# A change to a kernel

A Trainium2 kernel in raw Bass. Each change is traced through the code before it is run; then its result is given, and at the end why.

## The inputs

From the reference program:

~~~python
kernel_name = 'mk_metaformer_d1_conv_nchw256_r4_e692e5'
~~~

The reference program's inputs, by name, type and shape:

~~~text
x: float32 [16, 64, 32, 32]
L0_conv_w1: float32 [64, 64, 2, 3]
L0_conv_gamma1: float32 [64]
L0_conv_beta1: float32 [64]
L0_conv_mean1: float32 [64]
L0_conv_var1: float32 [64]
L0_conv_w2: float32 [64, 64, 2, 3]
L0_conv_gamma2: float32 [64]
L0_conv_beta2: float32 [64]
L0_conv_mean2: float32 [64]
L0_conv_var2: float32 [64]
L0_ffn_gate_w: float32 [64, 16]
L0_ffn_gate_b: float32 [16]
L0_ffn_w1: float32 [16, 64, 128]
L0_ffn_w2: float32 [16, 64, 128]
L0_ffn_w3: float32 [16, 128, 64]
~~~

## The kernel

This version passes the check below. Parts that the changes do not touch are left out, as marked.

~~~python
from contextlib import ExitStack
import concourse.bass as bass
from concourse import mybir
ALU = mybir.AluOpType
ACT = mybir.ActivationFunctionType
AX = mybir.AxisListType
F32 = mybir.dt.float32
F32R = mybir.dt.float32r
BF16 = mybir.dt.bfloat16
F16 = mybir.dt.float16
U32 = mybir.dt.uint32
I32 = mybir.dt.int32
P = 128
# ... lines 14 to 19 left out
LINES = 20
PER_LINE = 4
def times(a, b):
    if a == 0 or b == 0:
        return 0
    return (0, 1, 2, 3)[1 + (a - 1 + b - 1) % 3]
def expert_on(line, place):
# ... lines 27 to 33 stand in the diff
    B, C, H, W = x.shape
    E, D, HID = ffn_w1.shape
    _, _, KH, KW = w1.shape
    HW = H * W
    PAIRS = B // 2
    CW = 512
    CH = HW // CW
    ROWS = CW // W
    TPC = CW // P
    TILES = 2 * CH * TPC
    TOKENS = B * HW
    PAGES = TOKENS // P + LINES - 1
    BY = 4
    GROUPS = -(-PAGES // BY)
    STRIDE = 2 * D
    PAYLOADS = 4
    LOADS = 8
# ... lines 51 to 57 left out
    pages = nc.dram_tensor("pages", [GROUPS * BY * P, ROW], F32, kind="Internal").ap()
    results = nc.dram_tensor("results", [TOKENS, D], F32, kind="Internal").ap()
    with ExitStack() as ctx:
        def sb(name, shape, dt):
            return ctx.enter_context(nc.sbuf_tensor(name, shape, dt))
        def bank(name, cols=CW):
            return ctx.enter_context(nc.psum_tensor(name, [P, cols], F32))
        def sem(name):
            return ctx.enter_context(nc.semaphore(name))
# ... lines 67 to 86 left out
        rank_int = sb("rank_int", [P, E], I32)
        place_int = sb("place_int", [P, 1], I32)
        place_bits = sb("place_bits", [P, 8], I32)
        place = sb("place", [P, 8], F32)
        counted = sb("counted", [P, 8], I32)
        counted_f = sb("counted_f", [P, 8], F32)
# ... lines 93 to 99 stand in the diff
        up_w = sb("up_w", [P, E, 2, HID], F32R)
        down_raw = sb("down_raw", [P, E, D], F32)
        down_w = sb("down_w", [P, E, STRIDE], F16)
        blank = up_w[:, :, :, :].rearrange("p e m h -> p (e m h)").bitcast(F32)[:, 0:37 * ROW]
        blank = blank.rearrange("p (r w) -> p r w", w=ROW)
# ... lines 105 to 108 left out
        scales = sb("scales", [P, 2], F32)
# ... lines 110 to 117 left out
        rstd = sb("rstd", [P, 2, TILES], F32)
# ... lines 119 to 134 left out
        chosen = sb("chosen", [P, TILES, E], BF16)
        by_x = sb("by_x", [P, TILES, PER_LINE], F32)
        sided = sb("sided", [P, TILES, PER_LINE], F32)
        chosen_t = sb("chosen_t", [P, 2, P], BF16)
# ... lines 139 to 147 stand in the diff
        payload = [sb(f"payload{i}", [P, TILES, ROW], F32) for i in range(PAYLOADS)]
        filled_int = sb("filled_int", [P, LINES], I32)
        left_int = sb("left_int", [P, LINES], I32)
        left_b = sb("left_b", [P, LINES], BF16)
# ... lines 152 to 158 stand in the diff
        back = sb("back", [P, LINES], F32)
        base_old = sb("base_old", [P, LINES], F32)
        page_in = [sb(f"page_in{i}", [P, BY, D + ROW], F32) for i in range(LOADS)]
        xs_hi = [sb(f"xs_hi{i}", [P, CW], F32R) for i in range(2)]
# ... lines 163 to 174 left out
        turn = [bank(f"turn{i}") for i in range(2)]
# ... lines 176 to 182 left out
        count_ps = lines[:, 0:TILES * LINES].rearrange("p (t l) -> p t l", l=LINES)
        rank_ps = lines[:, 0:(TILES + 1) * LINES].rearrange("p (t l) -> p t l", l=LINES)
        table_link = sem("table_link")
        bn_in, gate_in, conv_in, down_in = sem("bn_in"), sem("gate_in"), sem("conv_in"), sem("down_in")
        up_in = [sem(f"up_in{m}") for m in range(2)]
        x_loaded = [sem(f"x_loaded{i}") for i in range(2)]
        blanked = sem("blanked")
# ... lines 190 to 196 stand in the diff
        guessed = [sem(f"guessed{n}") for n in range(2)]
        refined = [sem(f"refined{n}") for n in range(2)]
        weights_placed = sem("weights_placed")
        widened, norm_ready, x_ln_ready = sem("widened"), sem("norm_ready"), sem("x_ln_ready")
        conv1_ready, relu1_ready, conv1_read = sem("conv1_ready"), sem("relu1_ready"), sem("conv1_read")
        conv2_ready, conv2_read, relu_ready, x2_ready = sem("conv2_ready"), sem("conv2_read"), sem("relu_ready"), sem("x2_ready")
        centered2, squared2, copied2 = sem("centered2"), sem("squared2"), sem("copied2")
        var2_ready, var2_read, rstd2_ready = sem("var2_ready"), sem("var2_read"), sem("rstd2_ready")
        turned_ready, channels_ready = sem("turned_ready"), sem("channels_ready")
        gate_ready, gate_read, route_link = sem("gate_ready"), sem("gate_read"), sem("route_link")
        gap_ready, gap_done = sem("gap_ready"), sem("gap_done")
        chosen_ready, chosen_turned, chosen_read = sem("chosen_ready"), sem("chosen_turned"), sem("chosen_read")
        counts_ready, hot_ready, ranks_ready, slots_ready = sem("counts_ready"), sem("hot_ready"), sem("ranks_ready"), sem("slots_ready")
        scattered = [sem(f"scattered{i}") for i in range(PAYLOADS)]
        page_loaded = [sem(f"page_loaded{i}") for i in range(LOADS)]
        rows_turned, xs_hi_ready, xs_ready = sem("rows_turned"), sem("xs_hi_ready"), sem("xs_ready")
        up_ready, silu_done, hidden_done = sem("up_ready"), sem("silu_done"), sem("hidden_done")
        scaled_done = sem("scaled_done")
        hidden_turned, hi_done, lo_done = sem("hidden_turned"), sem("hi_done"), sem("lo_done")
        down_done, low_read, result_ready = sem("down_done"), sem("low_read"), sem("result_ready")
        returned = [sem(f"returned{i}") for i in range(LOADS)]
        result_loaded = [sem(f"result_loaded{q}") for q in range(PAIRS)]
# ... lines 219 to 227 stand in the diff
        def pages_of(g):
            return min(BY, PAGES - BY * g)
        def groups_of_pair(q):
            return -(-(TILES * (q + 1) + LINES - 1) // BY)
        EARLY = PAIRS - 2
        back_step = {TILES * q + 54 + 2 * c: (q, c) for q in range(EARLY) for c in range(CH)}
        last_down = {BY * g + pages_of(g) + LAG: g for g in range(GROUPS)}
        @block.sync
        def _(sp):
# ... lines 237 to 241 left out
            sp.dma_start(conv_raw[0:C, :], w1.rearrange("o c i j -> o (c i j)")).then_inc(conv_in, 16)
            sp.dma_start(conv_raw[C:P, :], w2.rearrange("o c i j -> o (c i j)")).then_inc(conv_in, 16)
            for i, v in enumerate((gamma1, beta1, mean1, var1, gamma2, beta2, mean2, var2)):
                sp.dma_start(bn_rows[i:i + 1, :], v.rearrange("(one c) -> one c", one=1)).then_inc(bn_in, 16)
            sp.wait_ge(pool_made, PM_GATE)
            for half in range(2):
                sp.dma_start(gate_mat[half * D:(half + 1) * D, half, :], gate_w).then_inc(gate_in, 16)
# ... lines 249 to 254 left out
            sp.dma_start(down_raw[:, :, :], ffn_w3.rearrange("e h d -> h e d")).then_inc(down_in, 16)
# ... lines 256 to 268 left out
            for g in range(GROUPS):
# ... lines 270 to 272 left out
                rows = pages[g * BY * P:(g * BY + n) * P, :].rearrange("(n p) w -> p n w", p=P)
# ... lines 274 to 290 left out
            for c in range(CH):
                half = slice(c * TILES // 2, (c + 1) * TILES // 2)
                sp.dma_start(result_in[(PAIRS - 1) % 2][:, half, :], result_rows(PAIRS - 1)[:, half, :])\
                    .then_inc(last_loaded[c], 16)
            for i in range(OUTS):
                sp.wait_ge(stored[i], sum(16 if q < EARLY else 16 * CH for q in range(i, PAIRS, OUTS)))
        @block.gpsimd
        def _(pool):
            pool.memset(ident[:, :], 0.0).then_inc(pool_made, 1)
            pool.memset(mean_mat[:, :], 0.0).then_inc(pool_made, 1)
            pool.wait_ge(pool_made, 2)
            pool.affine_select(out=ident[:, :], in_=ident[:, :], compare_op=ALU.not_equal, fill=1.0,
                               base=0, pattern=[[-1, P]], channel_multiplier=1).then_inc(pool_made, 1)
            for half in range(2):
                pool.wait_ge(pool_made, PM_IDENT + half)
                pool.memset(mean_mat[half * C:(half + 1) * C, half * C:(half + 1) * C], 1.0 / C)\
                    .then_inc(pool_made, 1)
            pool.wait_ge(pool_made, 5)
            pool.memset(mean_col[:, :], 0.0).then_inc(pool_made, 1)
            pool.memset(minus_half[:, :], -0.5).then_inc(pool_made, 1)
            pool.wait_ge(pool_made, 7)
            pool.memset(mean_col[0:C, 0:1], 1.0 / C).then_inc(pool_made, 1)
            pool.wait_ge(pool_made, 8)
            pool.memset(mean_col[C:P, 1:2], 1.0 / C).then_inc(pool_made, 1)
            pool.wait_ge(pool_made, 9)
            pool.memset(gate_mat[:, :, :], 0.0).then_inc(pool_made, 1)
            pool.iota(rank_int[:, :], [[-1, E]], base=E, channel_multiplier=0).then_inc(pool_made, 1)
            pool.wait_ge(pool_made, PM_GATE)
            pool.iota(place_int[:, :], [[0, 1]], base=0, channel_multiplier=1).then_inc(pool_made, 1)
            pool.iota(counted[:, :], [[1, 8]], base=0, channel_multiplier=0).then_inc(pool_made, 1)
            pool.iota(token_int[:, :], [[1, TILES]], base=0, channel_multiplier=TILES).then_inc(pool_made, 1)
            pool.memset(upper[:, :], 1.0).then_inc(pool_made, 1)
# ... lines 323 to 336 stand in the diff
                        out=pages, out_offset=bass.IndirectOffsetOnAxis(ap=slot_int[q % PAYLOADS][:, t:t + 1], axis=0),
                        in_=payload[q % PAYLOADS][:, t, :], in_offset=None)\
                        .then_inc(scattered[q % PAYLOADS], 16)
            for q in range(PAIRS):
                scatter(q)
            for n in range(PAGES):
# ... lines 343 to 345 left out
                pool.indirect_dma_start(
# ... lines 347 to 349 left out
                    bounds_check=TOKENS - 1, oob_is_err=False).then_inc(returned[g % LOADS], 16)
        @block.scalar
        def _(act):
            act.preload_act_table_set("natural_log_exp_and_others")
            act.wait_ge(dve_made, 1)
            act.activation(warm[:, 1:2], warm[:, 0:1], ACT.Copy).then_inc(signed, 1)
# ... lines 356 to 380 left out
            def root(n, q):
# ... lines 382 to 388 left out
                act.activation(guess[:, n, :], log_var[:, n, :], ACT.Exp, scale=-0.5).then_inc(guessed[n], 1)
            def wide(c, q):
# ... lines 391 to 393 left out
                half = TILES // 2
                act.activation(rstd_wide[:, c * half:(c + 1) * half, :],
                               rstd[:, 0, c * half:(c + 1) * half].unsqueeze(2).to_broadcast([P, half, C]), ACT.Copy)\
                    .then_inc(widened, 1)
# ... lines 398 to 415 left out
                    if q == PAIRS - 1:
                        act.wait_ge(var2_ready, q)
                act.activation(sq[:, cols(c)], cen[c], ACT.Square).then_inc(squared2, 1)
            def copy2(c, q):
# ... lines 420 to 425 stand in the diff
                    act.wait_ge(weights_placed, q)
                act.activation(gap_tanh[:, :], gap[:, :], ACT.Tanh, scale=0.5).then_inc(gap_done, 1)
            def chosen_copy(q):
                act.wait_ge(chosen_turned, q + 1)
                if q:
                    act.wait_ge(counts_ready, q)
                act.activation(chosen_t[:, :, :].rearrange("p a n -> p (a n)"), chosen_ps, ACT.Square)\
                    .then_inc(chosen_read, 1)
            def make_hi(m):
                if m == 0:
# ... lines 436 to 446 stand in the diff
                if 0 <= b < PAIRS:
                    for c in range(CH):
                        square2(c, b)
# ... lines 450 to 458 left out
                if a < PAIRS:
                    for c in range(CH):
                        sign(c, a)
                    for c in range(CH):
# ... lines 463 to 468 stand in the diff
                    for c in range(CH):
                        relu(c, s)
                if a < PAIRS:
# ... lines 472 to 478 left out
            def rows_high(g):
                act.wait_ge(rows_turned, g + 1)
                if g >= 2:
                    act.wait_ge(up_ready, BY * (g - 1))
                width = pages_of(g) * P
                act.activation(xs_hi[g % 2][:, 0:width], small[:, 0:width], ACT.Copy).then_inc(xs_hi_ready, 1)
            def silu(n):
# ... lines 486 to 492 left out
                for j in range(SCALED):
                    last = act.activation(scaled[n % 2][:, j * HID:(j + 1) * HID],
                                          up[n % 2][:, (2 * j + 1) * HID:(2 * j + 2) * HID], ACT.Copy,
                                          scale=page_in[g % LOADS][:, k, D + AT_WEIGHT + j:D + AT_WEIGHT + j + 1])
                last.then_inc(scaled_done, 1)
# ... lines 498 to 524 left out
        def _(pe):
            def transpose_taps():
                pe.wait_ge(taps_signed, 2)
                turned_taps = turn[0][:, :].bitcast(BF16)
                for t in range(len(TAPS)):
                    last = pe.transpose(turned_taps[:, t * P:(t + 1) * P],
# ... lines 531 to 536 left out
            def center(c, q):
# ... lines 538 to 543 left out
                for half in range(2):
                    at = slice(c * CW + half * CW // 2, c * CW + (half + 1) * CW // 2)
                    last = pe.matmul(cen[c][:, half * CW // 2:(half + 1) * CW // 2], center_mat[:, :],
                                     x_in[q % 2][:, at], start=True, stop=True)
                last.then_inc(centered, 1)
            def center2(c, q):
# ... lines 550 to 553 left out
                for half in range(2):
                    at = slice(c * CW + half * CW // 2, c * CW + (half + 1) * CW // 2)
                    last = pe.matmul(cen[c][:, half * CW // 2:(half + 1) * CW // 2], center_mat[:, :],
                                     x2[:, q, at], start=True, stop=True)
                last.then_inc(centered2, 1)
            def conv(which, c, q):
# ... lines 560 to 567 left out
                for t, (i, j) in enumerate(TAPS):
                    last = pe.matmul(cv[c], conv_w[:, which, t, :],
# ... lines 570 to 572 left out
            def variance(n, q):
# ... lines 574 to 582 left out
                for j in range(TILES // 2):
                    last = pe.matmul(var_ps[n][:, 2 * j:2 * j + 2], sq[:, j * P:(j + 1) * P], mean_col[:, :],
                                     start=True, stop=True)
                last.then_inc((var_ready, var2_ready)[n], 1)
            def norm(c, q):
# ... lines 588 to 592 left out
                for t in range(TPC):
                    j = c * TPC + t
                    last = pe.transpose(turn[c][:, t * P:(t + 1) * P],
                                        rstd_wide[:, 2 * j:2 * j + 2, :].rearrange("p a c -> p (a c)"), ident[:, :])
                last.then_inc(norm_ready, 1)
            def turn_channels(c, q):
# ... lines 599 to 602 left out
                for t in range(TPC):
                    j = c * TPC + t
                    last = pe.transpose(turn[c][:, t * P:(t + 1) * P], xc2[:, j * P:(j + 1) * P], ident[:, :])
                last.then_inc(turned_ready, 1)
            def gate(q):
                pe.wait_ge(var2_read, q + 1)
                for j in range(TILES // 2):
                    last = pe.matmul(gate_ps[:, j * 2 * E:(j + 1) * 2 * E], xc2[:, j * P:(j + 1) * P],
                                     gate_mat[:, :, :].rearrange("p a e -> p (a e)"), start=True, stop=True)
                last.then_inc(gate_ready, 1)
            def turn_chosen(q):
# ... lines 614 to 616 left out
                for half in range(2):
                    last = pe.transpose(chosen_ps[:, half * P:(half + 1) * P],
# ... lines 619 to 621 left out
            def count(q):
                pe.wait_ge(chosen_read, q + 1)
                for half in range(2):
                    last = pe.matmul(lines[:, half * 8 * LINES:(half + 1) * 8 * LINES], chosen_t[:, half, :],
                                     incident[:, :, :].rearrange("p t l -> p (t l)"), start=True, stop=True)
                last.then_inc(counts_ready, 1)
            def rank(q):
# ... lines 629 to 632 left out
                for s in range(1, TILES + 1):
                    last = pe.matmul(rank_ps[:, s:TILES + 1, :], ones_b[:, :], line_hot[:, 0:TILES + 1 - s, :],
# ... lines 635 to 637 left out
            for t in range(PAIRS + 3):
# ... lines 639 to 666 left out
                if a < PAIRS:
                    if a == 0:
                        pe.wait_ge(pool_made, PM_GATE)
                        pe.wait_ge(dve_made, DM_TWICE + 1)
                        pe.wait_ge(weights_made, 1)
# ... lines 672 to 681 left out
            def turn_rows(g):
                pe.wait_ge(page_loaded[g % LOADS], 32 * (g // LOADS + 1))
                if g:
                    pe.wait_ge(xs_ready, g)
                for k in range(pages_of(g)):
# ... lines 687 to 697 stand in the diff
                if k == 0:
                    pe.wait_ge(xs_ready, g + 1)
                if n >= 2:
                    pe.wait_ge(hidden_done, n - 1)
                weights = up_w[:, :, :, :].rearrange("p e m h -> p (e m h)")
                for j, e in enumerate(experts):
# ... lines 704 to 706 left out
                    last = pe.matmul(target, xs_lo[g % 2][:, k * P:(k + 1) * P], weights[:, bass.ds(e * 2, 2 * HID)],
                                     start=False, stop=True)
                last.then_inc(up_ready, 1)
            def turn_hidden(n):
# ... lines 711 to 717 left out
                for j in range(PER_LINE):
                    last = pe.transpose(turn[n % 2][:, j * P:(j + 1) * P], hidden[n % 3][:, j * P:(j + 1) * P],
                                        ident[:, :])
                last.then_inc(hidden_turned, 1)
            def down_product(n, experts):
# ... lines 723 to 728 left out
                at = k * 2 * D
                for j, e in enumerate(experts):
                    pe.matmul(lines[:, at:at + 2 * D], hidden_hi[n % 3][:, j * P:(j + 1) * P],
                              weights[:, bass.ds(e, 2 * D)], start=(j == 0), stop=False, skip_group_check=True)
                    last = pe.matmul(lines[:, at:at + D], hidden_lo[n % 3][:, j * P:(j + 1) * P],
                                     weights[:, bass.ds(e, D)], start=False, stop=(j == PER_LINE - 1),
                                     skip_group_check=True)
                last.then_inc(down_done, 1)
            def turn_back(c, q, target):
                pe.wait_ge(result_loaded[q] if q < PAIRS - 1 else last_loaded[c], 16)
                for t in range(TPC):
                    j = c * TPC + t
                    last = pe.transpose(target[:, t * P:(t + 1) * P],
                                        result_in[q % 2][:, 2 * j:2 * j + 2, :].rearrange("p a d -> p (a d)"),
                                        ident[:, :])
                last.then_inc(back_ready, 1)
            pe.wait_ge(weights_made, WM_LARGEST)
            pe.wait_ge(channels_ready, CH * PAIRS)
            pe.transpose(turn[0][0:3, 0:P], largest[:, :], ident[:, :]).then_inc(reduced, 1)
# ... lines 748 to 753 stand in the diff
                if n < PAGES:
                    up_product(n, experts[n])
                if n % BY == 1 and n // BY + 1 < GROUPS:
                    turn_rows(n // BY + 1)
# ... lines 758 to 771 left out
        def _(dve):
# ... lines 773 to 775 left out
            dve.memset(blank[:, :, AT_TOKEN:AT_TOKEN + 1].bitcast(I32), NOWHERE).then_inc(tables_made, 1)
            dve.wait_ge(pool_made, PM_MEAN - 1)
            dve.tensor_copy(ident_b[:, :], ident[:, :]).then_inc(dve_made, 1)
            dve.tensor_tensor(center_mat[:, :], ident[:, :], mean_mat[:, :], ALU.subtract).then_inc(dve_made, 1)
# ... lines 780 to 783 left out
            dve.wait_ge(pool_made, PM_GATE)
            dve.tensor_copy(first_rank[:, :], rank_int[:, :]).then_inc(dve_made, 1)
            raw = bn_raw[:, :].rearrange("p (k v) -> p k v", k=2)
            def batch_norms(part):
# ... lines 788 to 792 left out
                if part == 1:
                    dve.wait_ge(bn_turned, 1)
                    dve.tensor_copy(bn_raw[:, :], turn[1][:, 0:8]).then_inc(dve_made, 1)
                    dve.wait_ge(dve_made, DM_TWICE + 1)
                    dve.tensor_scalar(bn_tmp[:, :, 0:1], raw[:, :, 3:4], EPS_BN, None, ALU.add).then_inc(dve_made, 1)
                    return
                dve.wait_ge(pool_made, PM_BN)
                dve.tensor_tensor(bn[:, :, 0:1], bn_tmp[:, :, 0:1], raw[:, :, 0:1], ALU.mult).then_inc(dve_made, 1)
                dve.wait_ge(dve_made, DM_EPS + 1)
                dve.tensor_tensor(bn_tmp[:, :, 1:2], raw[:, :, 2:3], bn[:, :, 0:1], ALU.mult).then_inc(dve_made, 1)
                dve.wait_ge(dve_made, DM_EPS + 2)
                dve.tensor_tensor(bn[:, :, 1:2], raw[:, :, 1:2], bn_tmp[:, :, 1:2], ALU.subtract).then_inc(dve_made, 1)
                dve.wait_ge(dve_made, DM_ALL)
            def place_taps():
# ... lines 807 to 810 left out
                for half in range(2):
                    rows = slice(half * C, (half + 1) * C)
                    for k in range(2):
                        last = dve.tensor_copy(conv_w[rows, k, :, rows], turned_taps[rows, :, k, :])
                last.then_inc(weights_made, 1)
            def make_tables():
                dve.wait_ge(pool_made, PM_TABLES)
                dve.tensor_copy(upper_b[:, :], upper[:, :])
                dve.memset(ones_b[:, :], 1.0)
                dve.memset(line_hot[:, TILES:TILES + 1, :], 0.0)
# ... lines 821 to 831 stand in the diff
                    .then_inc(tables_made, 1)
                dve.tensor_scalar(place_bits[:, 5:6], place_int[:, :], 4, None, ALU.logical_shift_right)\
                    .then_inc(tables_made, 1)
                dve.wait_ge(tables_made, 6)
# ... lines 836 to 839 left out
                dve.tensor_scalar(place[:, 2:3], place[:, 4:5], 3.0, None, ALU.is_equal).then_inc(tables_made, 1)
                dve.wait_ge(tables_made, 8)
                dve.tensor_reduce(place[:, 3:4], place[:, 0:3], AX.X, ALU.add).then_inc(tables_made, 1)
# ... lines 843 to 845 left out
            def more_tables():
                link = table_link
                y, one, two = place_bits[:, 0:1], place_bits[:, 4:5], place_bits[:, 6:7]
# ... lines 849 to 851 left out
                dve.tensor_tensor(place_bits[:, 3:4], place_bits[:, 2:3], one, ALU.bitwise_xor).then_inc(link, 1)
# ... lines 853 to 860 left out
                dve.tensor_tensor(on_tile[:, :], place[:, 5:6].to_broadcast([P, 8]), counted_f[:, :],
                                  ALU.is_equal).then_inc(link, 1)
# ... lines 863 to 866 left out
            def find_largest(m):
# ... lines 868 to 873 left out
                dve.tensor_reduce(largest[:, m:m + 1], source, AX.X, ALU.max, apply_absolute_value=True)\
                    .then_inc(weights_made, 1)
            def scale_weights():
                def then(ins, count):
                    ins.then_inc(weights_made, 1)
                    dve.wait_ge(weights_made, count)
                dve.wait_ge(reduced, 1)
                dve.tensor_reduce(largest_of[:, :], turn[0][0:3, 0:P], AX.X, ALU.max).then_inc(spread_ready, 1)
                dve.wait_ge(spread_ready, 1)
                dve.tensor_scalar(largest_on[:, :], ident[0:3, 0:3], largest_of[:, 0:1], None, ALU.mult)\
                    .then_inc(spread_ready, 1)
                dve.wait_ge(reduced, 2)
                then(dve.tensor_scalar(largest[:, :], turn[1][:, 0:3], LEAST_WEIGHT, None, ALU.max), 5)
                then(dve.tensor_tensor(largest[:, 1:2], largest[:, 0:1], largest[:, 1:2], ALU.mult), 6)
                then(dve.reciprocal(scales[:, :], largest[:, 1:3]), 7)
                then(dve.tensor_scalar(scales[:, 0:1], scales[:, 0:1], 2.0 ** 14 / D ** 2, None, ALU.mult), 8)
                then(dve.tensor_scalar(scales[:, 1:2], scales[:, 1:2], 2.0 ** 14, None, ALU.mult), 9)
                then(dve.tensor_scalar(scales[:, :].bitcast(U32), scales[:, :].bitcast(U32), EXPONENT_BITS, None,
# ... lines 892 to 910 stand in the diff
                links += 1
                ins.then_inc(route_link, 1)
            def settled(back=0):
                dve.wait_ge(route_link, links - back)
            def spread(a, n):
                return a.unsqueeze(2).to_broadcast([P, TILES, n])
            def x_norm(c, q):
                dve.wait_ge(norm_ready, CH * q + c + 1)
                dve.wait_ge(copied, CH * q + c + 1)
                dve.tensor_tensor(x_ln[:, cols(c)], turn[c][:, :], xc[:, cols(c)], ALU.mult).then_inc(x_ln_ready, 1)
            def conv2(c, q):
                dve.wait_ge(conv2_ready, CH * q + c + 1)
                dve.wait_ge(x_ln_ready, CH * q + c + 1)
                dve.scalar_tensor_tensor(out=bn_sum[:, cols(c)], in0=cv[c], scalar=bn[:, 1, 0:1],
                                         in1=x_ln[:, cols(c)], op0=ALU.mult, op1=ALU.add).then_inc(conv2_read, 1)
            def residual(c, q):
                dve.wait_ge(relu_ready, CH * q + c + 1)
                dve.tensor_tensor(x2[:, q, cols(c)], x_in[q % 2][:, cols(c)], bn_sum[:, cols(c)], ALU.add)\
# ... lines 929 to 936 stand in the diff
                dve.wait_ge(refined[n], q + 1)
                dve.scalar_tensor_tensor(out=slack[:, n, :], in0=var_ps[n], scalar=eps, in1=slack[:, n, :],
                                         op0=ALU.add, op1=ALU.mult).then_inc((var_read, var2_read)[n], 1)
# ... lines 940 to 955 stand in the diff
                then(dve.tensor_reduce(best[:, n, :], logits[:, :, :], AX.X, ALU.max))
                if n == 1:
                    settled()
                    dve.tensor_tensor(gap[:, :], best[:, 0, :], best[:, 1, :], ALU.subtract).then_inc(gap_ready, 1)
                settled()
                then(dve.tensor_tensor(match[:, :, :], logits[:, :, :], spread(best[:, n, :], E), ALU.is_equal))
                settled()
                then(dve.tensor_tensor(key[:, :, :], match[:, :, :], ranks(), ALU.mult))
                settled()
                then(dve.tensor_reduce(best[:, 2 + n, :], key[:, :, :], AX.X, ALU.max))
                settled()
                then(dve.tensor_tensor(pick[:, :, :], key[:, :, :], spread(best[:, 2 + n, :], E), ALU.is_equal))
                settled()
            def score(q):
                dve.wait_ge(gate_ready, q + 1)
                dve.tensor_tensor(logits[:, :, :], gate_ps.rearrange("p (t e) -> p t e", e=E),
                                  spread(rstd[:, 1, :], E), ALU.mult).then_inc(gate_read, 1)
                dve.wait_ge(gate_read, q + 1)
                then(dve.tensor_tensor(logits[:, :, :], logits[:, :, :],
                                       gate_bias[:, :].unsqueeze(1).to_broadcast([P, TILES, E]), ALU.add))
            def first_choice():
                settled()
# ... lines 978 to 980 left out
            def second_choice(q):
# ... lines 982 to 985 left out
                dve.tensor_tensor(chosen[:, :, :], pick1[:, :, :], pick2[:, :, :], ALU.subtract).then_inc(chosen_ready, 1)
# ... lines 987 to 991 left out
            def find_line(q):
                dve.wait_ge(counts_ready, q + 1)
                if q:
                    dve.wait_ge(ranks_ready, q)
                dve.tensor_scalar(line_hot[:, 0:TILES, :], count_ps, 1.5, None, ALU.is_ge).then_inc(hot_ready, 1)
            def line_parts(q):
# ... lines 998 to 1020 stand in the diff
                settled()
                dve.tensor_tensor(payload[q % PAYLOADS][:, :, AT_WEIGHT:AT_WEIGHT + PER_LINE], sided[:, :, :],
                                  by_x[:, :, :], ALU.mult).then_inc(weights_placed, 1)
            def paging(q):
                total = rank_ps[:, TILES, :]
# ... lines 1026 to 1030 left out
                settled()
                then(dve.tensor_tensor(full[:, :], filled_int[:, :], left_int[:, :], ALU.subtract))
                then(dve.tensor_scalar(now[:, :], left_int[:, :], 0.0, None, ALU.is_gt))
                settled()
                then(dve.tensor_tensor(added[:, :], now[:, :], was[:, :], ALU.subtract))
                settled()
# ... lines 1037 to 1050 stand in the diff
                settled()
                then(dve.scalar_tensor_tensor(out=base_old[:, :], in0=filled_int[:, :], scalar=float(P),
                                              in1=back[:, :], op0=ALU.is_lt, op1=ALU.mult))
                settled()
                then(dve.tensor_tensor(base_old[:, :], base_old[:, :], offset[:, :], ALU.add))
                settled()
                then(dve.tensor_tensor(base[:, :], base_old[:, :], full[:, :], ALU.add))
            def slots(q):
# ... lines 1059 to 1068 left out
                then(dve.tensor_tensor(rank_old[:, :, :], rank_old[:, :, :], line_hot[:, 0:TILES, :], ALU.mult))
                settled()
                then(dve.tensor_reduce(slot[:, :], rank_old[:, :, :], AX.X, ALU.add))
                then(dve.tensor_copy(left_b[:, :], left_int[:, :]))
                settled(1)
                if q >= PAYLOADS:
# ... lines 1075 to 1080 stand in the diff
            batch_norms(2)
            make_tables()
            more_tables()
            for t in range(PAIRS + 4):
# ... lines 1085 to 1089 left out
                if 0 <= r < PAIRS:
                    first_choice()
                if 0 <= b < PAIRS:
                    newton(1, b)
# ... lines 1094 to 1101 stand in the diff
                if 0 <= s < PAIRS:
                    for c in range(CH):
                        conv2(c, s)
                    for c in range(CH):
                        residual(c, s)
                if a < PAIRS:
                    newton(0, a)
                if 0 <= r < PAIRS:
                    find_line(r)
                    line_parts(r)
# ... lines 1112 to 1117 stand in the diff
            for m in range(3):
                make_low(m)
            def rows_low(g):
                width = pages_of(g) * P
                dve.wait_ge(xs_hi_ready, g + 1)
                dve.tensor_tensor(xs_lo[g % 2][:, 0:width], small[:, 0:width], xs_hi[g % 2][:, 0:width].bitcast(F32),
                                  ALU.subtract).then_inc(xs_ready, 1)
            def hide(n):
# ... lines 1126 to 1130 left out
                for j in range(SCALED, PER_LINE):
                    at = slice(j * HID, (j + 1) * HID)
# ... lines 1133 to 1137 left out
                dve.tensor_tensor(hidden[n % 3][:, 0:SCALED * HID], scaled[n % 2][:, 0:SCALED * HID],
                                  act_s[n % 2][:, 0:SCALED * HID], ALU.mult).then_inc(hidden_done, 1)
# ... lines 1140 to 1143 left out
            def add_halves(g):
                n = pages_of(g)
                dve.wait_ge(low_read, g + 1)
                if g >= LOADS:
                    dve.wait_ge(returned[g % LOADS], 16 * BY * (g // LOADS))
# ... lines 1149 to 1192 left out
~~~

## The check

Each version is built for the chip and then run in the instruction-level simulator with its race detector on. The run must end, and the outputs must be finite and agree with the reference within bounds. A version can fail by a data race, a semaphore race, a deadlock, NaN or inf, wrong values, a read of memory that it has not written, or a refusal by the build. The simulator fills memory that was never written with NaN and refuses most reads of bytes that still belong to an earlier tile.

## Change 1, to the kernel above

~~~diff
--- before.py
+++ after.py
@@ -27,7 +27,7 @@
     if line >= 16:
         return 4 * (line - 16) + place
     return 4 * place + (times(line // 4, place) ^ (line % 4))
-AT_OFFSET, AT_WEIGHT, AT_TOKEN, ROW = 64, 68, 72, 76
+AT_WEIGHT, AT_TOKEN, ROW = 64, 68, 72
 NOWHERE = 1 << 20
 def metaformer_kernel(nc, x, w1, gamma1, beta1, mean1, var1, w2, gamma2, beta2, mean2, var2,
                       gate_w, gate_b, ffn_w1, ffn_w2, ffn_w3, out):
@@ -93,7 +93,11 @@
         on_line = sb("on_line", [P, LINES], F32)
         on_tile = sb("on_tile", [P, 8], F32)
         incident = sb("incident", [P, 8, LINES], BF16)
-        codes = sb("codes", [P, LINES], F32)
+        expert_of = sb("expert_of", [P, PER_LINE, LINES], F32)
+        line_int = sb("line_int", [P, LINES], I32)
+        line_number = sb("line_number", [P, LINES], F32)
+        page_row_int = sb("page_row_int", [P, 2], I32)
+        page_row = sb("page_row", [P, 2], F32)
         token_int = sb("token_int", [P, TILES], I32)
         both_eps = sb("both_eps", [P, 2], F32)
         up_raw = sb("up_raw", [P, 2, E, HID], F32)
@@ -139,9 +143,6 @@
         by_y = sb("by_y", [P, TILES, PER_LINE], F32)
         line_hot = sb("line_hot", [P, TILES + 1, LINES], BF16)
         upright = sb("upright", [P, TILES], F32)
-        coded = sb("coded", [P, TILES, LINES], F32)
-        code = sb("code", [P, TILES], F32)
-        code_int = sb("code_int", [P, TILES], I32)
         rank_old = sb("rank_old", [P, TILES, LINES], F32)
         slot = sb("slot", [P, TILES], F32)
         slot_int = [sb(f"slot_int{i}", [P, TILES], U32) for i in range(PAYLOADS)]
@@ -152,7 +153,15 @@
         full = sb("full", [P, LINES], F32)
         begun = [sb(f"begun{i}", [P, LINES], F32) for i in range(2)]
         added = sb("added", [P, LINES], F32)
-        summed = sb("summed", [P, 1 + LINES], F32)
+        opened = sb("opened", [P, PAIRS, 1 + LINES], F32)
+        reached = sb("reached", [P, 2, PAIRS * (1 + LINES)], F32)
+        total_reached = sb("total_reached", [P, 2], F32)
+        pairs_behind = sb("pairs_behind", [P, 2], F32)
+        line_of = sb("line_of", [P, 2], F32)
+        on_page = sb("on_page", [P, 2, LINES], F32)
+        expert_on_page = sb("expert_on_page", [P, 2, PER_LINE, LINES], F32)
+        roster_f = sb("roster_f", [P, 2, PER_LINE], F32)
+        roster = sb("roster", [P, 2, PER_LINE], I32)
         all_one = sb("all_one", [P, LINES], F32)
         offset = sb("offset", [P, LINES], F32)
         base = sb("base", [P, LINES], F32)
@@ -190,7 +199,7 @@
         pool_made, dve_made, tables_made = sem("pool_made"), sem("dve_made"), sem("tables_made")
         taps_signed, taps_turned, bn_turned = sem("taps_signed"), sem("taps_turned"), sem("bn_turned")
         weights_made, hi_made, lo_made, reduced = sem("weights_made"), sem("hi_made"), sem("lo_made"), sem("reduced")
-        spread_ready = sem("spread_ready")
+        spread_ready, roster_made, experts_set = sem("spread_ready"), sem("roster_made"), sem("experts_set")
         centered, signed, squared, copied = sem("centered"), sem("signed"), sem("squared"), sem("copied")
         var_ready, var_read, rstd_ready = sem("var_ready"), sem("var_read"), sem("rstd_ready")
         log_made = [sem(f"log_made{n}") for n in range(2)]
@@ -219,9 +228,9 @@
         last_loaded = [sem(f"last_loaded{c}") for c in range(CH)]
         back_ready, back_read = sem("back_ready"), sem("back_read")
         stored = [sem(f"stored{i}") for i in range(OUTS)]
-        PM_IDENT, PM_MEAN, PM_GATE, PM_TABLES, PM_BN = 3, 8, 11, 36, 37
+        PM_IDENT, PM_MEAN, PM_GATE, PM_TABLES, PM_BN = 3, 8, 11, 18, 19
         DM_CENTER, DM_ZEROS, DM_TWICE, DM_EPS, DM_ALL = 5, 8, 10, 12, 15
-        WM_LARGEST, WM_SCALED, WM_ALL = 4, 13, 14
+        WM_LARGEST, WM_SCALES = 4, 10
         block = ctx.enter_context(nc.Block())
         def cols(c):
             return slice(c * CW, (c + 1) * CW)
@@ -323,14 +332,17 @@
             pool.wait_ge(pool_made, 15)
             pool.affine_select(out=upper[:, :], in_=upper[:, :], compare_op=ALU.is_gt, fill=0.0,
                                base=0, pattern=[[1, P]], channel_multiplier=-1).then_inc(pool_made, 1)
-            for l in range(LINES):
-                number = sum(expert_on(l, j) << (4 * j) for j in range(PER_LINE))
-                pool.memset(codes[:, l:l + 1], float(number)).then_inc(pool_made, 1)
+            pool.iota(line_int[:, :], [[1, LINES]], base=1, channel_multiplier=0).then_inc(pool_made, 1)
+            pool.iota(page_row_int[:, :], [[P * P, 2]], base=0, channel_multiplier=P).then_inc(pool_made, 1)
             pool.wait_ge(dve_made, DM_EPS)
             pool.tensor_tensor(bn_tmp[:, :, 0:1], bn_tmp[:, :, 0:1],
                                minus_half[:, 0:2].unsqueeze(2), ALU.pow).then_inc(pool_made, 1)
+            for j in range(PER_LINE):
+                for l in range(LINES):
+                    pool.memset(expert_of[:, j, l:l + 1], float(expert_on(l, j) * STRIDE)).then_inc(experts_set, 1)
             pool.wait_ge(blanked, 64)
             def scatter(q):
+                pool.wait_ge(channels_ready, CH * (q + 1))
                 pool.wait_ge(slots_ready, q + 1)
                 for t in range(TILES):
                     pool.indirect_dma_start(
@@ -420,6 +432,16 @@
                 if q and c == 0:
                     act.wait_ge(gate_ready, q)
                 act.activation(xc2[:, cols(c)], cen[c], ACT.Copy).then_inc(copied2, 1)
+            def channels(c, q):
+                act.wait_ge(turned_ready, CH * q + c + 1)
+                act.wait_ge(rstd2_ready, q + 1)
+                if c == 0 and q >= PAYLOADS:
+                    act.wait_ge(scattered[q % PAYLOADS], 16 * TILES * (q // PAYLOADS))
+                for j in range(TILES // 2):
+                    t = c * TILES // 2 + j
+                    last = act.activation(payload[q % PAYLOADS][:, t, 0:C], turn[c][:, j * C:(j + 1) * C], ACT.Copy,
+                                          scale=rstd[:, 1, t:t + 1])
+                last.then_inc(channels_ready, 1)
             def gap_tangent(q):
                 act.wait_ge(gap_ready, q + 1)
                 if q:
@@ -436,11 +458,15 @@
                     act.wait_ge(blanked, 64)
                     act.wait_ge(up_in[0], 32)
                 else:
-                    act.wait_ge(weights_made, WM_SCALED)
-                if m < 2:
-                    act.activation(up_w[:, :, m, :], up_raw[:, m, :, :], ACT.Copy).then_inc(hi_made, 1)
+                    act.wait_ge(weights_made, WM_SCALES)
+                if m == 0:
+                    act.activation(up_w[:, :, 0, :], up_raw[:, 0, :, :], ACT.Copy).then_inc(hi_made, 1)
+                elif m == 1:
+                    act.activation(up_w[:, :, 1, :], up_raw[:, 1, :, :], ACT.Copy, scale=scales[:, 0:1])\
+                        .then_inc(hi_made, 1)
                 else:
-                    act.activation(down_w[:, :, 0:D], down_raw[:, :, :], ACT.Copy).then_inc(hi_made, 1)
+                    act.activation(down_w[:, :, 0:D], down_raw[:, :, :], ACT.Copy, scale=scales[:, 1:2])\
+                        .then_inc(hi_made, 1)
             act.wait_ge(dve_made, DM_ZEROS)
             for t in range(PAIRS + 3):
                 a, s, b, r = t, t - 1, t - 2, t - 3
@@ -463,6 +489,9 @@
                         square(c, a)
                     for c in range(CH):
                         copy(c, a)
+                if 0 <= b < PAIRS:
+                    for c in range(CH):
+                        channels(c, b)
                 if r >= 0:
                     chosen_copy(r)
                 if 0 <= s < PAIRS:
@@ -687,11 +716,10 @@
                     last = pe.transpose(small[:, k * P:(k + 1) * P], page_in[g % LOADS][:, k, 0:2 * D], ident[:, :])
                 last.then_inc(rows_turned, 1)
             def experts_of(n):
-                g, k = n // BY, n % BY
                 _, values = nc.values_load_multi_w_load_instructions(
-                    page_in[g % LOADS][0:1, k, D + AT_OFFSET:D + AT_OFFSET + PER_LINE].bitcast(I32),
+                    roster[n % P:n % P + 1, n // P, :],
                     engines=[mybir.EngineType.PE], min_val=0, max_val=(E - 1) * STRIDE,
-                    skip_runtime_bounds_check_because="every row's offsets are masked to an expert's number when made")
+                    skip_runtime_bounds_check_because="the offsets are sums of one of a line's experts and zeros")
                 return values
             def up_product(n, experts):
                 g, k = n // BY, n % BY
@@ -748,6 +776,7 @@
             pe.wait_ge(spread_ready, 2)
             pe.matmul(turn[1][:, 0:3], three_ones[:, :], largest_on[:, :], start=True, stop=True).then_inc(reduced, 1)
             pe.wait_ge(lo_made, 3)
+            pe.wait_ge(roster_made, 8)
             turn_rows(0)
             experts = {0: experts_of(0)}
             for n in range(PAGES + LAG):
@@ -821,11 +850,15 @@
                 dve.memset(left_b[:, :], 0.0)
                 dve.memset(begun[0][:, :], 0.0)
                 dve.memset(base[:, :], 0.0)
-                dve.memset(summed[:, :], 0.0)
+                dve.memset(opened[:, :, :], 0.0)
+                dve.tensor_copy(line_number[:, :], line_int[:, :])
+                dve.tensor_copy(page_row[:, :], page_row_int[:, :])
                 dve.memset(all_one[:, :], 1.0)
                 dve.memset(three_ones[:, :], 1.0)
                 for i in range(PAYLOADS):
-                    dve.memset(payload[i][:, :, AT_TOKEN:ROW], 0.0)
+                    dve.memset(payload[i][:, :, AT_TOKEN + 1:ROW], 0.0)
+                    dve.tensor_scalar(payload[i][:, :, AT_TOKEN:AT_TOKEN + 1].bitcast(I32), token_int[:, :].unsqueeze(2),
+                                      i * TILES * P, None, ALU.add)
                 dve.tensor_copy(counted_f[:, :], counted[:, :]).then_inc(tables_made, 1)
                 dve.tensor_scalar(place_bits[:, 0:1], place_int[:, :], 3, None, ALU.bitwise_and).then_inc(tables_made, 1)
                 dve.tensor_scalar(place_bits[:, 4:5], place_int[:, :], 2, 3, ALU.logical_shift_right, ALU.bitwise_and)\
@@ -892,19 +925,19 @@
                                        ALU.bitwise_and), 10)
                 then(dve.scalar_tensor_tensor(out=unscale[:, 0:1], in0=scales[:, 0:1], scalar=2.0, in1=scales[:, 1:2],
                                               op0=ALU.mult, op1=ALU.mult), 11)
-                dve.tensor_scalar(down_raw[:, :, :], down_raw[:, :, :], scales[:, 1:2], None, ALU.mult)\
-                    .then_inc(weights_made, 1)
-                dve.tensor_scalar(up_raw[:, 1, :, :], up_raw[:, 1, :, :], scales[:, 0:1], None, ALU.mult)\
-                    .then_inc(weights_made, 1)
                 dve.reciprocal(unscale[:, 1:2], unscale[:, 0:1]).then_inc(weights_made, 1)
             def make_low(m):
                 dve.wait_ge(hi_made, m + 1)
-                if m < 2:
-                    dve.tensor_tensor(up_w[D:P, :, m, :], up_raw[D:P, m, :, :], up_w[D:P, :, m, :].bitcast(F32),
+                if m == 0:
+                    dve.tensor_tensor(up_w[D:P, :, 0, :], up_raw[D:P, 0, :, :], up_w[D:P, :, 0, :].bitcast(F32),
                                       ALU.subtract).then_inc(lo_made, 1)
+                elif m == 1:
+                    dve.scalar_tensor_tensor(out=up_w[D:P, :, 1, :], in0=up_raw[D:P, 1, :, :], scalar=scales[D:P, 0:1],
+                                             in1=up_w[D:P, :, 1, :].bitcast(F32), op0=ALU.mult, op1=ALU.subtract)\
+                        .then_inc(lo_made, 1)
                 else:
-                    dve.tensor_tensor(down_w[:, :, D:2 * D], down_raw[:, :, :], down_w[:, :, 0:D],
-                                      ALU.subtract).then_inc(lo_made, 1)
+                    dve.scalar_tensor_tensor(out=down_w[:, :, D:2 * D], in0=down_raw[:, :, :], scalar=scales[:, 1:2],
+                                             in1=down_w[:, :, 0:D], op0=ALU.mult, op1=ALU.subtract).then_inc(lo_made, 1)
             links = 0
             def then(ins):
                 nonlocal links
@@ -929,8 +962,8 @@
                     .then_inc(x2_ready, 1)
             def newton(n, q):
                 dve.wait_ge(guessed[n], q + 1)
-                if n == 0 and q:
-                    dve.wait_ge(widened, CH * q)
+                if q:
+                    dve.wait_ge((widened, channels_ready)[n], CH * q)
                 eps = (EPS_CONV_LN, EPS_TOKEN_LN)[n]
                 dve.scalar_tensor_tensor(out=slack[:, n, :], in0=guess[:, n, :], scalar=-0.5, in1=guess[:, n, :],
                                          op0=ALU.mult, op1=ALU.mult).then_inc(refined[n], 1)
@@ -940,16 +973,6 @@
                 dve.wait_ge((var_read, var2_read)[n], q + 1)
                 dve.scalar_tensor_tensor(out=rstd[:, n, :], in0=slack[:, n, :], scalar=1.5, in1=guess[:, n, :],
                                          op0=ALU.add, op1=ALU.mult).then_inc((rstd_ready, rstd2_ready)[n], 1)
-            def channels(c, q):
-                dve.wait_ge(turned_ready, CH * q + c + 1)
-                dve.wait_ge(rstd2_ready, q + 1)
-                if c == 0 and q >= PAYLOADS:
-                    dve.wait_ge(scattered[q % PAYLOADS], 16 * TILES * (q // PAYLOADS))
-                half = slice(c * TILES // 2, (c + 1) * TILES // 2)
-                dve.tensor_tensor(payload[q % PAYLOADS][:, half, 0:C],
-                                  turn[c][:, :].rearrange("p (t d) -> p t d", d=C),
-                                  rstd[:, 1, half].unsqueeze(2).to_broadcast([P, TILES // 2, C]), ALU.mult)\
-                    .then_inc(channels_ready, 1)
             def ranks():
                 return first_rank[:, :].unsqueeze(1).to_broadcast([P, TILES, E])
             def top_one(n, pick):
@@ -998,23 +1021,12 @@
                 rows = payload[q % PAYLOADS]
                 dve.wait_ge(hot_ready, q + 1)
                 then(dve.tensor_reduce(upright[:, :], line_hot[:, 0:TILES, 16:LINES], AX.X, ALU.max))
-                then(dve.tensor_tensor(coded[:, :, :], line_hot[:, 0:TILES, :],
-                                       codes[:, :].unsqueeze(1).to_broadcast([P, TILES, LINES]), ALU.mult))
-                settled(1)
+                settled()
                 then(dve.copy_predicated(by_x[:, :, :], spread(upright[:, :].bitcast(U32), PER_LINE), by_y[:, :, :]))
-                settled(1)
-                then(dve.tensor_reduce(code[:, :], coded[:, :, :], AX.X, ALU.add))
-                settled()
-                then(dve.tensor_copy(code_int[:, :], code[:, :]))
-                settled()
-                at = rows[:, :, AT_OFFSET:AT_OFFSET + PER_LINE].bitcast(I32)
-                for j in range(PER_LINE):
-                    shift = 7 - 4 * j
-                    then(dve.tensor_scalar(at[:, :, j], code_int[:, :], abs(shift), 15 * STRIDE,
-                                           ALU.logical_shift_left if shift > 0 else ALU.logical_shift_right,
-                                           ALU.bitwise_and))
-                then(dve.tensor_scalar(rows[:, :, AT_TOKEN:AT_TOKEN + 1].bitcast(I32), token_int[:, :].unsqueeze(2),
-                                       q * TILES * P, None, ALU.add))
+                if q >= PAYLOADS:
+                    dve.wait_ge(scattered[q % PAYLOADS], 16 * TILES * (q // PAYLOADS))
+                    then(dve.tensor_scalar(rows[:, :, AT_TOKEN:AT_TOKEN + 1].bitcast(I32), token_int[:, :].unsqueeze(2),
+                                           q * TILES * P, None, ALU.add))
             def weights(q):
                 dve.wait_ge(gap_done, q + 1)
                 then(dve.tensor_tensor(sided[:, :, :], by_x[:, :, :], spread(gap_tanh[:, :], PER_LINE), ALU.add))
@@ -1037,14 +1049,17 @@
                 then(dve.scalar_tensor_tensor(out=added[:, :], in0=added[:, :], scalar=float(P), in1=full[:, :],
                                               op0=ALU.mult, op1=ALU.add))
                 settled()
-                then(dve.tensor_tensor_scan(out=summed[:, 1:], data0=all_one[:, :], data1=added[:, :],
-                                            initial=summed[:, 0:1], op0=ALU.mult, op1=ALU.add))
+                then(dve.tensor_tensor_scan(out=opened[:, q, 1:], data0=all_one[:, :], data1=added[:, :],
+                                            initial=opened[:, q, 0:1], op0=ALU.mult, op1=ALU.add))
                 settled()
                 then(dve.scalar_tensor_tensor(out=offset[:, :], in0=was[:, :], scalar=-float(P),
-                                              in1=summed[:, 0:LINES], op0=ALU.mult, op1=ALU.add))
-                settled()
-                then(dve.tensor_copy(summed[:, 0:1], summed[:, LINES:LINES + 1]))
-                settled(1)
+                                              in1=opened[:, q, 0:LINES], op0=ALU.mult, op1=ALU.add))
+                settled()
+                if q + 1 < PAIRS:
+                    then(dve.tensor_copy(opened[:, q + 1, 0:1], opened[:, q, LINES:LINES + 1]))
+                    settled(1)
+                else:
+                    settled()
                 then(dve.tensor_tensor(back[:, :], base[:, :], offset[:, :], ALU.subtract))
                 settled()
                 then(dve.tensor_tensor(back[:, :], back[:, :], was[:, :], ALU.mult))
@@ -1075,6 +1090,30 @@
                     dve.wait_ge(scattered[q % PAYLOADS], 16 * TILES * (q // PAYLOADS))
                 settled()
                 dve.tensor_copy(slot_int[q % PAYLOADS][:, :], slot[:, :]).then_inc(slots_ready, 1)
+            def make_roster():
+                def step(ins, count):
+                    ins.then_inc(roster_made, 1)
+                    dve.wait_ge(roster_made, count)
+                ends = 1 + LINES
+                dve.wait_ge(experts_set, PER_LINE * LINES)
+                settled()
+                step(dve.tensor_tensor(reached[:, :, :], page_row[:, :].unsqueeze(2).to_broadcast([P, 2, PAIRS * ends]),
+                                       opened[:, :, :].rearrange("p q l -> p (q l)").unsqueeze(1)
+                                       .to_broadcast([P, 2, PAIRS * ends]), ALU.is_ge), 1)
+                step(dve.tensor_reduce(total_reached[:, :], reached[:, :, :], AX.X, ALU.add), 2)
+                step(dve.tensor_reduce(pairs_behind[:, :], reached[:, :, :].rearrange("p h (q l) -> p h q l", l=ends)
+                                       [:, :, :, LINES], AX.X, ALU.add), 3)
+                step(dve.scalar_tensor_tensor(out=line_of[:, :], in0=pairs_behind[:, :], scalar=-float(ends),
+                                              in1=total_reached[:, :], op0=ALU.mult, op1=ALU.add), 4)
+                step(dve.tensor_tensor(on_page[:, :, :], line_of[:, :].unsqueeze(2).to_broadcast([P, 2, LINES]),
+                                       line_number[:, :].unsqueeze(1).to_broadcast([P, 2, LINES]), ALU.is_equal), 5)
+                for h in range(2):
+                    last = dve.tensor_tensor(expert_on_page[:, h, :, :],
+                                             on_page[:, h, :].unsqueeze(1).to_broadcast([P, PER_LINE, LINES]),
+                                             expert_of[:, :, :], ALU.mult)
+                step(last, 6)
+                step(dve.tensor_reduce(roster_f[:, :, :], expert_on_page[:, :, :, :], AX.X, ALU.add), 7)
+                step(dve.tensor_copy(roster[:, :, :], roster_f[:, :, :]), 8)
             batch_norms(0)
             place_taps()
             batch_norms(1)
@@ -1094,8 +1133,6 @@
                 if 0 <= r < PAIRS:
                     second_choice(r)
                 if 0 <= b < PAIRS:
-                    for c in range(CH):
-                        channels(c, b)
                     score(b)
                 if 0 <= r < PAIRS:
                     places(r)
@@ -1112,6 +1149,7 @@
                 if a < PAIRS:
                     for c in range(CH):
                         x_norm(c, a)
+            make_roster()
             for m in range(3):
                 find_largest(m)
             scale_weights()
~~~

### Trace

1. Hunks in order.
- Row layout: `AT_OFFSET` goes, `ROW` 76 to 72. This touches payload, pages, blank and page_in.
- Semaphores: `roster_made`, `experts_set`. Constants: `PM_TABLES, PM_BN` = 18, 19; `WM_SCALES` = 10.
- Pool: two iotas, 80 memsets, a `channels_ready` wait in `scatter`.
- ACT: `channels` moves in from DVE; `make_hi` scales.
- PE: `experts_of` reads `roster`.
- DVE: tables, `make_low`, a `newton` wait, a shorter `line_parts`, `paging` on `opened`, `make_roster`.

2. Sizes. `blank` holds 37 rows per DMA, and `blanked` 64 is four DMAs, so 148 pages suits GROUPS*BY. With TILES 16 and 20 lines, PAGES = 147, TOKENS = 16384, PAIRS = 8. `blank` now needs 37*72 = 2664 words, and shrinks. SBUF growth is a few hundred bytes against savings in payload and page_in; the total cannot be formed.

3. Pool counts. Up to `upper` there are 15 increments, and the affine_select is 16. `line_int` is 17, `page_row_int` 18, and the pow 19. These match 18 and 19. DVE waits for 18 before copying both iotas, and `token_int` (14) is covered for the new payload token writes. `experts_set` gets 4*20 = 80 and DVE waits for `PER_LINE * LINES` = 80.

4. Does the roster pick the right line? A page of row r opened by pair q and line l has `opened[q, l] <= r < opened[q, l+1]`. Earlier pairs give 21 each, and this pair gives l+1. `pairs_behind` counts q ends. So `line_of` = 21q + l + 1 - 21q = l + 1, and `line_int` has base 1. First page: r = 0, entries equal to 0 count, so the last line before the first nonempty extent is chosen properly. A middle page such as 130 is at partition 2, h = 1, with row 2*128 + 16384 = 130*128. Unopened pages give 168 - 8*21 = 0, no match, offset 0. Values e*128 feed `e * 2` and `e` as strides 256 and 128. The arithmetic holds.

5. `opened` in `paging`: the memset puts zeros at `[0, 0]`; the copy to `[q + 1, 0]` runs for q = 0..6, and q = 7 takes `else: settled()`. `settled(1)` leaves only that copy open, and `back` does not read it. Later settles in the same function cover it before the next scan.

6. `experts_of`: does PE read before the write? `pe.wait_ge(roster_made, 8)` stands before `experts_of(0)`, and step 8 is the copy into `roster`. The partition 0 restriction of the old read is gone; page 146 reads partition 18, column 1. The Trainium skill does not say whether a register load minds the partition.

7. Weights. `weights_made` is 1 after the taps, 4 after `find_largest`, then 5 to 10 through the exponent mask. So `WM_SCALES` = 10 is exactly when `scales` is final, and nothing writes it later. `make_hi(1)` reads `up_raw`, which `find_largest` has read on DVE before 10. The low parts compute raw*scale minus hi with operands all at D:P. The loaders' waits are in left-out lines. An ACT Copy with a [P,1] scale is already the form in `scaled`. Is `WM_ALL` used in an unseen line? The printed lines do not use it.

8. `channels` on ACT. It reads `turn[c]` behind `turned_ready` and `rstd[:, 1]` behind `rstd2_ready`. Overwriting `rstd[:, 1]` for q waits `channels_ready` 2q; for q = 1 that is 2, given by pair 0. `scatter` waits 2(q+1). Payload reuse at q = 4 waits `scattered[0]` at 256, sixteen scatters of 16. Scatter 4 cannot increment before channels 4, so the count is unambiguous. The position of `turn_channels` in the PE loop is in left-out lines, so a cycle with `chosen_copy` cannot be excluded or shown there.

9. Token columns. Pairs 0..3 use the table writes; pairs 4..7 rewrite behind the `scattered` wait. `slots` settles before `slots_ready`, and later columns are zeroed by `AT_TOKEN + 1:ROW`. Weights at 64..67 come from `weights`, channels from ACT. Every word of a row has a writer.

10. The removed block in `line_parts` carried waits too. Before, the `copy_predicated` into `by_x` was followed by `settled(1)`, `settled()`, `settled()`, so `by_x` was complete when the function ended. Now the function for q < 4 ends with `then(dve.copy_predicated(by_x...))` and no wait. For q = 5 it ends with that, a wait on old scatters, and the token op.

11. Who reads `by_x` next? `weights(q)` begins `dve.wait_ge(gap_done, q + 1)` and then at once `then(dve.tensor_tensor(sided..., by_x, ...))`. Its first `settled()` comes after that read. Does `gap_done` imply the `copy_predicated`? It follows `gap_ready`, incremented in `top_one` with n = 1, which runs in `second_choice`, before `line_parts`. So no.

12. What runs between? After `line_parts(r)` the loop has only `x_norm`, whose `norm_ready` and `copied` come from chains started before `line_parts`. From t = 8, `a < PAIRS` is false and even that goes. The next iteration opens with left-out lines 1085 to 1089; `weights`, `paging` and `slots` can only be called there, as the other loop lines are printed. If `weights` stands first, as in the order of definition, the read of `by_x` follows its write on DVE with no semaphore between. If `paging` stands first, its settles cover it. That order is not printed.

13. Does DVE order alone protect it? The Vector engine page of the Trainium skill says the drain does not make a same-engine read-after-write safe and that AWS's compiler treats one as needing a semaphore. The kernel's own habit agrees: `score` waits on its own `gate_read` before rereading `logits`.

14. `make_roster` has waits after each step; the two `expert_on_page` halves write disjoint places, and step 6 waits on the later one.

15. Weighing. Counts, page arithmetic and those new cross-engine handoffs whose waits are printed close. The one exposed place is `by_x`: the removed settles were all that ordered `copy_predicated` before `sided` if `weights` is called before `paging`. The forecast is a data race on `by_x`, with the call order in unseen lines as the main doubt.

Verdict before the run: it fails with a data race (chance of passing: 42 in 100).

### Result

The version failed with a data race.

~~~text
RaceCondition: Single-core race (core 0)
READ(rstd) without proper synchronization with prior op WRITE(rstd) which is DVE instruction #75, but this READ is only synchronized with DVE instructions through #74.
Prior Instruction I-14030 : DVE TensorScalarPtr wait:S[var2_read]>=1 out=[dt.float32@rstd_set+16:[[32, 128], [1, 16]]] in=[dt.float32@slack_set+16:[[32, 128], [1, 16]], 1.5, dt.float32@guess_set+16:[[32, 128], [1, 16]]] op0=AluOpType.add reverse0=False op1=AluOpType.mult reverse1=False apply_transpose=False is_tensor_scalar_addr=False is_scalar_tensor_tensor=True is_tensor_tensor_scan=False negate_second_output=False  update:S[rstd2_ready]++1
Current Instruction I-14032 : DVE TensorTensor wait:S[gate_ready]>=1 out=[dt.float32@logits_set:[[256, 128], [1, 256]]] in=[dt.float32@small_set+32:[[512, 128], [1, 256]], dt.float32@rstd_set+16:[[32, 128], [1, 16], [0, 16]]] op=AluOpType.mult  update:S[gate_read]++1
~~~

## Trying a fix

The message names `rstd`, not the `by_x` of steps 10 to 13. The prior write, I-14030, is the last instruction of `newton(1, 0)`: it writes `rstd[:, 1, :]` and raises `rstd2_ready`. The current read, I-14032, is the first multiply of `score(0)`; it waits only for `gate_ready` and is ordered after DVE through #74, while the write is #75. Before the change, `channels` stood ahead of `score` on DVE and waited `rstd2_ready` at q + 1. Moving it to ACT took that wait along. `score` must make its own wait, since ACT's orders nothing on DVE. The shortened `line_parts` has the same slip: its `copy_predicated` into `by_x` is left unsettled, so `weights` should settle before reading it; whether left-out calls already cover that is not shown.

~~~diff
--- before.py
+++ after.py
@@ -992,4 +992,5 @@
             def score(q):
                 dve.wait_ge(gate_ready, q + 1)
+                dve.wait_ge(rstd2_ready, q + 1)
                 dve.tensor_tensor(logits[:, :, :], gate_ps.rearrange("p (t e) -> p t e", e=E),
                                   spread(rstd[:, 1, :], E), ALU.mult).then_inc(gate_read, 1)
@@ -1030,4 +1031,5 @@
             def weights(q):
                 dve.wait_ge(gap_done, q + 1)
+                settled()
                 then(dve.tensor_tensor(sided[:, :, :], by_x[:, :, :], spread(gap_tanh[:, :], PER_LINE), ALU.add))
                 settled()
~~~

`newton(1, q)` raises `rstd2_ready` once per pair, so q + 1 is exactly the write that `score(q)` reads. `settled()` waits only for DVE increments already issued, so neither wait can deadlock, and no count or buffer changes. The run stopped in the first pair, so a later fault may still be hidden: the left-out PE waits around `turn`, the roster loads from other partitions, or the scaled weights. The printed handoffs there close, so a pass is likely. Chance of passing: 77 in 100.

The patched version passed the check.

The run confirms the patched version, not each hunk alone; it was not run on a chip. The `rstd2_ready` wait cures the reported fault; nothing of the change is given up. `settled()` in `weights` is unproven and redundant if the left-out calls put `paging` first. "ACT's orders nothing on DVE" is too wide: `newton` waits for `channels_ready`, though only for the next pair. "stopped in the first pair" means pair 0's `score`; pair 1's `newton(0, 1)` stands before it on DVE.

## Why change 1 failed

The Vector engine page of the Trainium skill gives the rule: the drain does not make a same-engine read-after-write safe. A wait on a semaphore removes the hazard; at q = 0, `second_choice`, whose `settled()` waits in `top_one` cover the write in later pairs, is skipped. DVE's own `channels` held the wait before.

On a chip, the eight gate matmuls start after the same `var2_read` as the write, which probably lands first, unguaranteed. Harm is unclear and was not run.

The trace in hindsight. The forecast of a data race was right, but by a wrong cause: steps 10 to 13 decided it on `by_x`.

Step 15 is false in "The one exposed place is `by_x`": `score` reads `rstd[:, 1, :]` without a wait on `rstd2_ready`. Step 8 followed that semaphore only for ACT, and step 13 cited `score` as a good example without testing its first read.

Step 2's "a few hundred bytes against savings" holds only as a net figure: the added and removed buffers grow by 1828 bytes per partition, and `payload` and `page_in` save 1536, which leaves 292.

Step 4 is false in "the last line before the first nonempty extent": at r = 0 the count picks the first nonempty line itself, as its own start is still 0. Step 7's "The low parts compute raw*scale minus hi with operands all at D:P" holds only for `make_low(1)`: `make_low(0)` has no scale, and `make_low(2)` works on all partitions. Neither slip bears on the failure.

Steps 11 and 12 rested on left-out lines for `second_choice` and the calls. The patched version closes the `by_x` doubt with `settled()` in `weights`; whether `by_x` raced without it was not run.

To carry over. When a block moves to another engine, list each semaphore wait it held and check every later operation on the old engine that relied on it, including reads of that engine's own earlier writes.
